# A change to a kernel

A Trainium2 kernel in raw Bass. Each change is traced through the code before it is run; then its result is given, and at the end why.

## The inputs

From the reference program:

~~~python
kernel_name = 'mk_recurrent_d1_jaxref_r2_9886c4'
_drawn_inputs = setup_inputs
def setup_inputs(seed: int=0):
    np.random.seed(seed)
    _w = jnp.asarray
    def _L0_attn_setup():
        import jax, jax.numpy as jnp
        import numpy as np
        D_MODEL = 512
        NUM_HEADS = 16
        HEAD_DIM = D_MODEL // NUM_HEADS
        THETA = 10000.0
        B, T = (4, 1024)
        def _cos_sin(seq_len, head_dim, theta):
            freqs = 1.0 / theta ** (jnp.arange(0, head_dim, 2, dtype=jnp.float32) / head_dim)
            t = jnp.arange(seq_len, dtype=jnp.float32)
            angles = jnp.outer(t, freqs)
            return jnp.concatenate([jnp.cos(angles), jnp.sin(angles)], axis=-1)
        def _apply_rope(x, cos_sin):
            x1 = x[..., 0::2]
            x2 = x[..., 1::2]
            half = x.shape[-1] // 2
            cos = cos_sin[:, :half]
            sin = cos_sin[:, half:]
            out = jnp.stack([x1 * cos - x2 * sin, x1 * sin + x2 * cos], axis=-1)
            return out.reshape(x.shape)
        key = jax.random.key(seed)
        k1, k2, k3 = jax.random.split(key, 3)
        x = jax.random.normal(k1, (B, T, D_MODEL), dtype=jnp.float32)
        W_qkv = jax.random.normal(k2, (3 * D_MODEL, D_MODEL), dtype=jnp.float32) * D_MODEL ** (-0.5)
        W_out = jax.random.normal(k3, (D_MODEL, D_MODEL), dtype=jnp.float32) * D_MODEL ** (-0.5)
        return {'x': x, 'W_qkv': W_qkv, 'W_out': W_out}
    _L0_attn_in = _L0_attn_setup()
    def _L0_ffn_setup():
        import jax, jax.numpy as jnp
        import numpy as np
        EMBED = 512
        NUM_EXPERTS = 8
        TOP_K = 2
        key = jax.random.key(seed)
        ks = jax.random.split(key, 6)
        scale = EMBED ** (-0.5)
        return {'x': jax.random.normal(ks[0], (4, 2048, EMBED), jnp.float32), 'router_w': jax.random.normal(ks[1], (EMBED, NUM_EXPERTS), jnp.float32) * scale, 'router_b': jnp.zeros((NUM_EXPERTS,), jnp.float32), 'we_gate': jax.random.normal(ks[2], (NUM_EXPERTS, EMBED, EMBED), jnp.float32) * scale, 'we_up': jax.random.normal(ks[3], (NUM_EXPERTS, EMBED, EMBED), jnp.float32) * scale, 'we_down': jax.random.normal(ks[4], (NUM_EXPERTS, EMBED, EMBED), jnp.float32) * scale}
    _L0_ffn_in = _L0_ffn_setup()
    _d = {'L0_attn_x': _L0_attn_in['x'], 'L0_attn_W_qkv': _L0_attn_in['W_qkv'], 'L0_attn_W_out': _L0_attn_in['W_out'], 'L0_ffn_router_w': _L0_ffn_in['router_w'], 'L0_ffn_router_b': _L0_ffn_in['router_b'], 'L0_ffn_we_gate': _L0_ffn_in['we_gate'], 'L0_ffn_we_up': _L0_ffn_in['we_up'], 'L0_ffn_we_down': _L0_ffn_in['we_down']}
    _x0 = _d['L0_attn_x']
    _d['L0_attn_x'] = jax.random.normal(jax.random.fold_in(jax.random.key(seed), 1), (4, 2048, 512), dtype=_x0.dtype)
    del _x0
    return _d
def setup_inputs(seed=0):
    import zlib
    import numpy as np
    out = dict(_drawn_inputs(seed))
    spreads = {'L0_ffn_router_b': (0.0, 0.643)}
    factors = {}
    for name, (base, spread) in spreads.items():
        noise = np.random.default_rng([zlib.crc32(name.encode()), seed]).standard_normal(out[name].shape)
        drawn = base * np.exp(spread * noise) if base else spread * noise
        out[name] = jnp.asarray(drawn.astype(out[name].dtype))
    for name, factor in factors.items():
        out[name] = (out[name] * factor).astype(out[name].dtype)
    return out
~~~

## The kernel

This version passes the check below. Parts that the changes do not touch are left out, as marked.

~~~python
import concourse.bass as bass
from concourse import mybir
from contextlib import ExitStack
B, T, D = 4, 2048, 512
H, DH = 16, 32
E = 8
P = 128
NTOK = B * T
KD = D // P
CH = 512
TPC = CH // P
NCH = NTOK // CH
CPB = T // CH
NT = NTOK // P
QUAD = P // DH
NG = H // QUAD
NIT = B * NG
BLK = 256
# ... lines 19 to 25 left out
UP = 1
PASSES = ((0, 0), (0, 1), (1, 0))
def build(nc, x, wqkvT, woutT, rwT, rb, wg, wu, wd, cos, sin, cmask, cmaskT, identb, ident, cst, out):
# ... lines 29 to 31 left out
    def dram(name, shape, dt):
        return nc.dram_tensor(name, shape, dt, kind="Internal").ap()
# ... lines 34 to 40 left out
    def scope(ctx, stage, sems=None):
        def sb(name, shape, dt):
            return ctx.enter_context(nc.sbuf_tensor(f"{stage}_{name}", shape, dt))
        def ps(name):
            return ctx.enter_context(nc.psum_tensor(f"{stage}_{name}", [P, 512], f32))
        def sem(name):
            s = ctx.enter_context(nc.semaphore(f"{stage}_{name}"))
            if sems is not None:
                sems.append(s)
            return s
        return sb, ps, sem
    with top:
        sb, _, _ = scope(top, "kept")
# ... lines 54 to 64 left out
def project(nc, scope, x, wqkvT, rwT, rb, cos, sin, ident, ident_sb, logits, qk_d, v_d, xn_d):
# ... lines 66 to 68 left out
    with ExitStack() as ctx:
        sems = []
        sb, ps, sem = scope(ctx, "project", sems)
# ... lines 72 to 76 left out
        with ExitStack() as c2:
            sb2, _, sem2 = scope(c2, "split")
# ... lines 79 to 84 left out
            def _(sp):
# ... lines 86 to 92 left out
            def _(dve):
# ... lines 94 to 118 left out
        tp = [ps(f"transposed{n}") for n in range(2)]
        qkp = [ps(f"qk_half{n}") for n in range(4)]
        vp = [ps(f"v_psum{n}") for n in range(2)]
# ... lines 122 to 141 left out
        def _(sp):
            for s in sems:
                sp.sem_inc(s, UP)
            for c in range(2):
                sp.dma_start(xin[c][:, :, :], rows(x, c)).then_inc(x_in[c], 16)
            with sp.Fori(0, B) as b:
                for c, j, _, _ in chunks(b):
                    sp.wait_ge(normed, (c + 1) * TPC + UP)
                    sp.sem_inc(moved_on, 1)
                    sp.dma_start(xin[j % 2][:, :, :], rows(x, c + 2)).then_inc(x_in[j % 2], 16)
                    for r in range(NPAIR):
                        q, m = c * NPAIR + r, r % 2
                        sp.wait_ge(r_hi, q * 2 + 2 + UP)
                        sp.sem_inc(moved_on, 1)
                        sp.wait_ge(r_lo[0], q + 1 + UP)
                        sp.sem_inc(moved_on, 1)
                        sp.wait_ge(r_lo[1], q + 1 + UP)
                        sp.sem_inc(moved_on, 1)
# ... lines 160 to 169 left out
        def _(dve):
            nc.vector.memset(eps[:, :], EPS).then_inc(eps_set, 1)
            def statistics(c, b, j):
# ... lines 173 to 177 left out
                dve.sem_inc(passed, 1)
                for t in range(TPC):
                    nc.vector.bn_aggr(mv[:, n, t, :], stats[:, n, t, :]).then_inc(agg, 1)
            def normalise(c, b, j, first=False):
# ... lines 182 to 188 left out
                for t in range(TPC):
                    nc.vector.tensor_scalar(xn[n][:, t, :], xin[n][:, t, :], mv[:, n, t, 0:1],
                                            rstd[:, n, t:t + 1], ALU.subtract, ALU.mult).then_inc(normed, 1)
# ... lines 192 to 205 left out
            with dve.Fori(0, B) as b:
                for c, j, b1, j1 in chunks(b):
# ... lines 208 to 211 left out
                    for r in range(NPAIR):
                        q, m = c * NPAIR + r, r % 2
                        dve.wait_ge(rots, (q - 1 if r else q) * 2 + UP)
                        for h, factors in ((0, (cs, sn)), (1, (sn, cs))):
                            dve.wait_ge(qk_full, q * 2 + h + 1 + UP)
                            for half in range(2):
                                nc.vector.tensor_tensor(prod[:, m, h, half, :], qkp[2 * m + h][:, :],
                                                        factors[half], ALU.mult).then_inc(prods, 1)
# ... lines 220 to 229 left out
        def _(pool):
            with pool.Fori(0, B) as b:
                for c, j, _, _ in chunks(b):
                    for r in range(NPAIR):
# ... lines 234 to 241 left out
                        nc.gpsimd.tensor_tensor(rot[:, 1, :], prod[:, m, 0, 1, :], prod[:, m, 1, 1, :],
                                                ALU.add).then_inc(rots, 1)
# ... lines 244 to 247 left out
        def _(act):
# ... lines 249 to 294 left out
        def _(pe):
            def turn(c, j, k):
# ... lines 297 to 302 left out
                for t in range(TPC):
                    last = nc.tensor.transpose(tp[k % 2][:, t * P:(t + 1) * P],
                                               xn[j % 2][:, t, k * P:(k + 1) * P], ident_sb[:, :])
                last.then_inc(tr, 1)
            for k in range(KD):
                turn(0, 0, k)
            with pe.Fori(0, B) as b:
                for c, j, b1, j1 in chunks(b):
# ... lines 311 to 313 left out
                    for t in range(TPC):
                        pe.wait_ge(v_cp, c * TPC + max(0, t - 1) + UP)
                        for m, (k, (a, w2)) in enumerate([(k, p) for k in range(KD) for p in PASSES]):
                            last = nc.tensor.matmul(vp[t % 2][:, :], xT[n][a][:, k, t * P:(t + 1) * P],
                                                    w[w2][:, k, 2 * D:3 * D], start=m == 0, stop=m == 3 * KD - 1)
                        last.then_inc(v_full, 1)
                    pe.wait_ge(v_cp, c * TPC + TPC - 1 + UP)
                    for m, (k, (a, w2)) in enumerate([(k, p) for k in range(KD) for p in PASSES]):
                        last = nc.tensor.matmul(vp[0][0:E, :], rw[w2][:, k, :], xT[n][a][:, k, :],
                                                start=m == 0, stop=m == 3 * KD - 1)
                    last.then_inc(rt_full, 1)
                    for r in range(NPAIR):
                        for h in range(2):
                            pe.wait_ge(prods, (c * NPAIR + (r - 1 if r >= 2 else 0)) * 4 + UP)
                            col = (2 * r + h) * P
                            for m, (k, (a, w2)) in enumerate([(k, p) for k in range(KD) for p in PASSES]):
                                last = nc.tensor.matmul(qkp[2 * (r % 2) + h][:, :], w[w2][:, k, col:col + P],
                                                        xT[n][a][:, k, :], start=m == 0, stop=m == 3 * KD - 1)
                            last.then_inc(qk_full, 1)
                            if (r, h) == (0, 1):
                                pe.wait_ge(lt_cp, c + 1 + UP)
                                pe.sem_inc(passed, 1)
                                for u in range(TPC):
                                    last = nc.tensor.transpose(vp[0][:, u * E:(u + 1) * E],
                                                               lt[:, n, u * P:(u + 1) * P], ident_sb[0:E, 0:E])
                                last.then_inc(rt_full, 1)
# ... lines 340 to 365 left out
def route(nc, scope, cst, ident_sb, logits, pos, wts, padpos, blk_e):
    f32 = mybir.dt.float32
    ALU, ACT, AX = mybir.AluOpType, mybir.ActivationFunctionType, mybir.AxisListType.X
    with ExitStack() as ctx:
        sb, ps, sem = scope(ctx, "route")
# ... lines 371 to 395 left out
        be = sb("block_expert", [1, NBLK], f32)
        cnt = ps("count_psum")
# ... lines 398 to 404 left out
        def _(sp):
# ... lines 406 to 408 left out
        def _(dve):
# ... lines 410 to 417 left out
            for n, src in enumerate((logits, m3)):
# ... lines 419 to 421 left out
                link(v.scalar_tensor_tensor(out=t3[:, :, :], in0=t3[:, :, :], scalar=-float(E), in1=iota,
                                            op0=ALU.mult, op1=ALU.add))
                link(v.tensor_reduce(idx[:, :], t3[:, :, :], AX, ALU.min))
                link(v.tensor_scalar(idx[:, :], idx[:, :], float(E), None, ALU.add))
                first = idx[:, :].rearrange("p (t o) -> p t o", o=1).to_broadcast([P, NT, E])
                link(v.tensor_tensor(hot[n][:, :, :], iota, first, ALU.is_equal))
                if n == 0:
                    link(v.scalar_tensor_tensor(out=m3[:, :, :], in0=hot[0][:, :, :], scalar=-3.0e38,
                                                in1=logits[:, :, :], op0=ALU.mult, op1=ALU.add))
# ... lines 431 to 433 left out
            link(v.tensor_scalar(wts[:, 1, :], ex[:, :], 1.0, None, ALU.add))
            link(v.reciprocal(wts[:, 0, :], wts[:, 1, :]))
            link(v.tensor_tensor(wts[:, 1, :], ex[:, :], wts[:, 0, :], ALU.mult))
            link(v.tensor_tensor(both[:, :, :].rearrange("p e t -> p t e"), hot[0][:, :, :], hot[1][:, :, :],
                                 ALU.add))
            link(v.tensor_tensor_scan(upto[:, :, :].rearrange("p e t -> p (e t)"), cs[:, C_RUN:C_LESS],
                                      both[:, :, :].rearrange("p e t -> p (e t)"), 0.0, ALU.mult, ALU.add))
# ... lines 441 to 446 left out
            link(v.tensor_reduce(nb[:, :], over[:, :, :], AX, ALU.add))
            link(v.tensor_tensor_scan(nbe[:, :], ones[:, 0:E], nb[:, :], 0.0, ALU.mult, ALU.add))
            link(v.tensor_tensor(start[:, :], nbe[:, :], nb[:, :], ALU.subtract))
            link(v.tensor_scalar(start[:, :], start[:, :], float(BLK), None, ALU.mult))
            link(v.tensor_tensor(row[:, :, :], upto[:, :, :], both[:, :, :], ALU.subtract))
            link(v.tensor_tensor(rest[:, :], start[:, :], cnt[:, 0:E], ALU.add))
            link(v.tensor_tensor(row[:, :, :], row[:, :, :], per_expert(rest[:, :], NT), ALU.add))
            for n in range(2):
                link(v.tensor_tensor(t3[:, :, :], hot[n][:, :, :], row[:, :, :].rearrange("p e t -> p t e"),
                                     ALU.mult))
                link(v.tensor_reduce(posf[:, n, :], t3[:, :, :], AX, ALU.add))
            link(v.tensor_copy(pos[:, :, :], posf[:, :, :]))
            link(v.tensor_scalar(pad[:, :], nb[:, :], float(BLK), None, ALU.mult))
            link(v.tensor_tensor(pad[:, :], pad[:, :], tot[:, :], ALU.subtract))
            link(v.tensor_scalar(rest[:, :], pad[:, :], -1.0, float(BLK), ALU.mult, ALU.add))
            link(v.tensor_tensor_scan(rest_to[:, :], ones[:, 0:E], rest[:, :], 0.0, ALU.mult, ALU.add))
            link(v.tensor_tensor(tail[:, :], rest_to[:, :], rest[:, :], ALU.subtract))
            link(v.tensor_tensor(tail[:, :], tail[:, :], pad[:, :], ALU.subtract))
            link(v.tensor_scalar(rest[:, :], nbe[:, :], float(BLK), None, ALU.mult))
            link(v.tensor_scalar(tail[:, :], tail[:, :], rest[:, E - 1:E], None, ALU.add))
            link(v.tensor_tensor(start[:, :], start[:, :], tot[:, :], ALU.add))
            r2 = cs[:, C_ROW:C_BLK].rearrange("p (o h) -> p o h", o=1).to_broadcast([P, E, 2])
            link(v.tensor_tensor(used[:, :, :], per_expert(pad[:, :], 2), r2, ALU.is_gt))
            link(v.tensor_tensor(inside[:, :, :], per_expert(start[:, :], 2), r2, ALU.add))
            link(v.tensor_tensor(outside[:, :, :], per_expert(tail[:, :], 2), r2, ALU.add))
            link(v.tensor_tensor(inside[:, :, :], inside[:, :, :], outside[:, :, :], ALU.subtract))
            link(v.tensor_tensor(inside[:, :, :], inside[:, :, :], used[:, :, :], ALU.mult))
            link(v.tensor_tensor(inside[:, :, :], inside[:, :, :], outside[:, :, :], ALU.add))
# ... lines 475 to 478 left out
            link(v.tensor_reduce(be[:, :], bc[:, :, :], AX, ALU.add))
# ... lines 480 to 482 left out
        def _(act):
# ... lines 484 to 486 left out
        def _(pe):
# ... lines 488 to 540 left out
def attend(nc, scope, qk_d, v_d, xn_d, attn_d, xs_d, cmask, cmaskT, identb, cst, ident_sb, pos, padpos):
# ... lines 542 to 545 left out
    SR, TR, PR, AR = 3, 3, 12, 4
# ... lines 547 to 549 left out
    at, count = {}, {}
    for step in first + [step for step in plan if step[1] < len(units)]:
        ring = {"S": "s", "M": "t", "T": "t", "F": "t"}.get(step[0])
        for key in (step[0], ring):
            if key:
                at[key, step] = count.get(key, 0)
                count[key] = at[key, step] + 1
# ... lines 557 to 562 left out
    with ExitStack() as ctx:
        sems = []
        sb, ps, sem = scope(ctx, "attend", sems)
# ... lines 566 to 587 left out
        sp_ = [ps(f"s_psum{n}") for n in range(SR)]
        tp_ = [ps(f"t_psum{n}") for n in range(TR)]
        o_ps, z_ps = ps("o_psum"), ps("z_psum")
        cst_in, set_up = sem("constants_in"), sem("set_up")
        kv_in, q_in = [sem(f"kv_in{n}") for n in range(2)], [sem(f"q_in{n}") for n in range(2)]
        s_full, s_used = sem("s_full"), sem("s_used")
# ... lines 594 to 603 left out
        def after(it, per, step, key):
            return it * per + at[key, step] + 1 + UP
# ... lines 606 to 608 left out
        def _(sp):
            for s in sems:
                sp.sem_inc(s, UP)
            sp.sem_inc(ot_done, CPB)
# ... lines 613 to 632 left out
            with sp.Fori(0, NIT // 2) as i:
                for n in range(2):
                    it = 2 * i + n
                    nxt = (it + 1) % NIT
                    for c in range(CPB):
                        last = ("T", units.index((c, QUAD - 1)), TPC * (c + 1) - 1)
                        sp.wait_ge(t_full, after(it, NTS, last, "t"))
                        sp.sem_inc(moved_on, 1)
                        if c == 1:
                            sp.wait_ge(v_done, it * NV + UP)
                            sp.sem_inc(moved_on, 1)
# ... lines 644 to 646 left out
                        sp.sem_inc(moved_on, 1)
# ... lines 648 to 653 left out
        def sum_of_pair(index):
            _, n, k = next(s for s in plan if s[0] == "A" and at["A", s] == index)
            return "Z", n, k
        @block.gpsimd
        def _(pool):
            nc.gpsimd.memset(zero[:, :], 0.0).then_inc(zeroed, 1)
            pool.wait_ge(zeroed, 1 + UP)
            with pool.Fori(0, NIT) as it:
                for step in plan:
                    kind, n, k = step
                    if kind == "A":
                        a, b = at["T", ("T", n, 2 * k)], at["T", ("T", n, 2 * k + 1)]
                        mine = at["A", step]
# ... lines 667 to 672 left out
                        nc.gpsimd.tensor_tensor(pair[:, mine % AR, :], pt[:, a % PR, :], pt[:, b % PR, :], ALU.add)\
                            .then_inc(paired, 1)
                    elif kind == "O":
# ... lines 676 to 678 left out
                        nc.gpsimd.tensor_tensor(ot[:, n, :], of[:, :], zf[:, n, :], ALU.mult).then_inc(ot_done, 1)
                    elif kind == "X":
# ... lines 681 to 688 left out
                        elif phase == 1:
                            pool.wait_ge(idx_in, it * (FT + 1) + n // 4 + 2 + UP)
                            pool.wait_ge(x_in, (tile + 1) * 16)
                            pool.sem_inc(passed, 1)
# ... lines 693 to 700 left out
                        elif phase == 3:
                            pool.wait_ge(sc_out, (tile + 1) * 32)
                            pool.sem_inc(passed, 1)
                            if n == 3:
                                pool.wait_ge(pads_out, (it + 1) * 16)
                                pool.sem_inc(passed, 1)
        @block.vector
        def _(dve):
# ... lines 709 to 714 left out
            def run(base, part):
                for it, step in steps(base, part):
                    kind, n, k = step
                    if kind == "S":
# ... lines 719 to 721 left out
                        dve.wait_ge(s_full, after(it, NS, step, "s"))
                        nc.vector.tensor_reduce(mx[:, n % 2, t, piece:piece + 1], sp_[at["s", step] % SR][:, 0:w],
# ... lines 724 to 736 left out
                        nc.vector.tensor_scalar(parts[:, :, KQ], m4[:, n % 2, :], -1.0, None, ALU.mult)\
                            .then_inc(m_hi, 1)
                        dve.wait_ge(m_hi, done)
                        nc.vector.scalar_tensor_tensor(out=rest[:, n % 2, :], in0=m4[:, n % 2, :], scalar=-1.0,
                                                       in1=parts[:, :, KQ], op0=ALU.mult, op1=ALU.subtract)\
# ... lines 742 to 755 left out
        def _(act):
            def run(base, part):
                for it, step in steps(base, part):
                    kind, n, k = step
                    c = units[n][0]
                    if kind == "T":
                        nv = at["T", step]
                        off = max(0, k - TPC * c) * P
                        before = next((s for s in plan if s[0] == "T" and at["T", s] == nv - PR), None)
                        if before is None:
                            act.wait_ge(z_done, it * NZ + UP)
                        else:
                            _, bn, bk = before
# ... lines 769 to 775 left out
                        nc.scalar.activation(pt[:, nv % PR, 0:CH - off], tp_[at["t", step] % TR][:, 0:CH - off],
                                             ACT.Exp, scale=SCALE).then_inc(t_used, 1)
                    elif kind == "M":
                        c, h = units[n]
                        act.wait_ge(t_full, after(it, NTS, step, "t"))
                        nc.scalar.activation(qt[c % 2][KQ:KM, h, :], tp_[at["t", step] % TR][KQ:KM, :], ACT.Copy)\
                            .then_inc(t_used, 1)
                    elif kind == "F":
                        act.wait_ge(ot_done, (it + 1) * CPB + n + UP)
                        act.wait_ge(t_full, after(it, NTS, step, "t"))
                        nc.scalar.activation(of[:, :], tp_[at["t", step] % TR][:, :], ACT.Copy).then_inc(t_used, 1)
# ... lines 787 to 795 left out
                    elif kind == "C":
# ... lines 797 to 800 left out
                        for t in range(TPC):
                            cols = slice(t * P, (t + 1) * P)
                            last = nc.scalar.activation(zf[h * DH:(h + 1) * DH, c, cols],
                                                        z_ps[t * DH:(t + 1) * DH, cols], ACT.Copy)
                        last.then_inc(z_cp, 1)
# ... lines 806 to 809 left out
        def _(pe):
            pe.wait_ge(cst_in, 4 * 16 + UP)
            pe.wait_ge(set_up, 6 + UP)
            def run(turns, half, part):
                for kind, n, k in part:
# ... lines 815 to 819 left out
                    if kind == "S":
# ... lines 821 to 826 left out
                        pe.wait_ge(s_used, ring_free(it, NS, at["s", step], SR))
                        dst = sp_[at["s", step] % SR]
# ... lines 829 to 831 left out
                        nc.tensor.matmul(dst[:, 0:w], qt[c % 2][0:KQ, h, t * P:(t + 1) * P],
                                         kk[0:KQ, h, piece * CH:piece * CH + w], start=piece < c, stop=True,
                                         skip_group_check=True).then_inc(s_full, 1)
                    elif kind == "M":
                        pe.wait_ge(m_done, it * NU + n + 1 + UP)
                        pe.wait_ge(t_used, ring_free(it, NTS, at["t", step], TR))
                        for t in range(TPC):
                            last = nc.tensor.matmul(tp_[at["t", step] % TR][:, t * P:(t + 1) * P],
                                                    mneg[n % 2][:, t, :], idb[:, :], start=True, stop=True)
                        last.then_inc(t_full, 1)
                    elif kind == "T":
                        if k == 0:
                            pe.wait_ge(t_used, after(it, NTS, ("M", n, 0), "t"))
                        pe.wait_ge(t_used, ring_free(it, NTS, at["t", step], TR))
                        off = max(0, k - TPC * c) * P
                        dst = tp_[at["t", step] % TR]
# ... lines 848 to 854 left out
                    elif kind == "V":
# ... lines 856 to 864 left out
                        nc.tensor.matmul(dst[g * DH:(g + 1) * DH, off:CH], vv[:, k, h * DH:(h + 1) * DH],
                                         pt[:, at["T", ("T", n, k)] % PR, 0:CH - off], start=c > 0 and k < QUAD,
                                         stop=k >= TPC * (c + 1) - QUAD, skip_group_check=True)\
                            .then_inc(v_done, 1)
                    elif kind == "Z":
                        dst = z_ps
                        npair = 2 * c
                        if k < npair:
                            pe.wait_ge(paired, after(it, NA, ("A", n, k), "A"))
                            off, src = 0, pair[:, at["A", ("A", n, k)] % AR, :]
                        else:
                            kb = k - npair + TPC * c
                            off = (k - npair) * P
                            src = pt[:, at["T", ("T", n, kb)] % PR, :]
                        if k == 0:
                            pe.wait_ge(z_cp, it * NU + n + UP)
                        for t in range(off // P, TPC):
                            g, cols = slice(t * DH, (t + 1) * DH), slice(t * P, (t + 1) * P)
                            last = nc.tensor.matmul(dst[g, cols], ones[:, :], src[:, t * P - off:(t + 1) * P - off],
                                                    start=k == 0, stop=k == sums_of(n) - TPC + t,
                                                    skip_group_check=True)
                        last.then_inc(z_done, 1)
                    elif kind == "F":
                        pe.wait_ge(o_cp, it * NU + (n + 1) * QUAD + UP)
                        pe.wait_ge(t_used, ring_free(it, NTS, at["t", step], TR))
                        for hh in range(QUAD):
                            last = nc.tensor.matmul(tp_[at["t", step] % TR][hh * DH:(hh + 1) * DH, :], sel[:, :],
                                                    o_ev[:, hh, :], start=True, stop=True)
                        last.then_inc(t_full, 1)
# ... lines 894 to 897 left out
def experts(nc, scope, wg, wu, wd, xs_d, ys_d, ident_sb, blk_e):
# ... lines 899 to 903 left out
    with ExitStack() as ctx:
        sems = []
        sb, ps, sem = scope(ctx, "experts", sems)
# ... lines 907 to 910 left out
        gate = [sb(f"gate{n}", [P, BLK], f32) for n in range(2)]
# ... lines 912 to 914 left out
        tps = [ps(f"x_psum{n}") for n in range(2)]
        gps, ups = [ps(f"gate_psum{n}") for n in range(2)], [ps(f"up_psum{n}") for n in range(2)]
        yps = [ps(f"y_psum{n}") for n in range(2)]
# ... lines 918 to 927 left out
        def _(sp):
            for s in sems:
                sp.sem_inc(s, UP)
# ... lines 931 to 940 left out
            with sp.Fori(0, NBLK // 2) as i:
                for n in range(2):
# ... lines 943 to 945 left out
                    sp.sem_inc(moved_on, 1)
                    load_rows(nxt, 1 - n)
                    for m in range(3):
                        sp.wait_ge(w_lo, b * PARTS + (m + 1) * KD + UP)
                        sp.sem_inc(moved_on, 1)
# ... lines 951 to 974 left out
        def _(pool):
# ... lines 976 to 983 left out
        def _(dve):
# ... lines 985 to 987 left out
            with dve.Fori(0, NBLK // 2) as i:
                for n in range(2):
                    b = 2 * i + n
                    dve.wait_ge(h_lo, b * KD + UP)
                    for f in range(KD):
                        dve.wait_ge(g_act, b * KD + f + 1 + UP)
                        nc.vector.tensor_tensor(hid[:, f, :], ups[f % 2][:, 0:BLK], gate[f % 2][:, :], ALU.mult)\
# ... lines 995 to 1003 left out
        def _(act):
# ... lines 1005 to 1007 left out
            with act.Fori(0, NBLK // 2) as i:
                for n in range(2):
                    b = 2 * i + n
                    act.wait_ge(y_full, b * RT + UP)
                    for f in range(KD):
                        act.wait_ge(gu, b * KD + f + 1 + UP)
                        nc.scalar.activation(gate[f % 2][:, :], gps[f % 2][:, 0:BLK], ACT.Silu).then_inc(g_act, 1)
                        if f < KD - 1:
                            high_part(act, b + 1, 1 - n, f * PPF)
                        act.wait_ge(h_mul, b * KD + f + 1 + UP)
                        nc.scalar.activation(hp[n][0][:, f, :], hid[:, f, :], ACT.Copy).then_inc(h_hi, 1)
                        if f < KD - 1:
                            for q in range(f * PPF + 1, (f + 1) * PPF):
                                high_part(act, b + 1, 1 - n, q)
                        if f == KD - 2:
                            rows_high(act, b + 1, 1 - n)
                    for q in range(PARTS - PPF, PARTS):
                        high_part(act, b + 1, 1 - n, q)
                    act.wait_ge(y_out[n], i * 16 + UP)
                    for t in range(RT):
                        act.wait_ge(y_full, b * RT + t + 1 + UP)
                        nc.scalar.activation(y[n][:, t, :], yps[t % 2][:, :], ACT.Copy).then_inc(y_cp, 1)
                    act.wait_ge(y_cp, (b + 1) * RT + UP)
                    act.dma_start(ys_d[bass.ds(b * BLK, BLK), :].rearrange("(t p) d -> p t d", p=P), y[n][:, :, :])\
                       .then_inc(y_out[n], 16)
            for n in range(2):
                act.wait_ge(y_out[n], NBLK // 2 * 16 + UP)
        @block.tensor
        def _(pe):
            def turn(b, n, count):
                pe.wait_ge(x_in[n], count * 16 + UP)
                pe.wait_ge(x_lo, b * 2 + UP)
                for k in range(KD):
                    for t in range(RT):
                        col = (k % 2) * BLK + t * P
                        last = nc.tensor.transpose(tps[k // 2][:, col:col + P],
                                                   xr[n][:, t, k * P:(k + 1) * P], ident_sb[:, :])
                    if k % 2:
                        last.then_inc(tr, 1)
            turn(0, 0, 1)
            with pe.Fori(0, NBLK // 2) as i:
                for n in range(2):
                    b = 2 * i + n
                    pe.wait_ge(x_lo, (b + 1) * 2 + UP)
                    pe.wait_ge(w_lo, b * PARTS + 2 * KD + UP)
                    for f in range(KD):
                        pe.wait_ge(h_mul, b * KD + (f - 1 if f >= 2 else 0) + UP)
                        for m, dst in ((0, gps[f % 2]), (1, ups[f % 2])):
                            for s, (k, (a, w2)) in enumerate([(k, p) for k in range(KD) for p in PASSES]):
                                last = nc.tensor.matmul(dst[:, 0:BLK], wp[n][w2][:, m, k, f * P:(f + 1) * P],
                                                        xT[n][a][:, k, :], start=s == 0, stop=s == 3 * KD - 1)
                        last.then_inc(gu, 1)
                        if f == KD - 2:
                            turn(b + 1, 1 - n, i + 1 + n)
                    pe.wait_ge(w_lo, (b + 1) * PARTS + UP)
                    pe.wait_ge(y_cp, b * RT + UP)
                    for ks in (range(KD - 1), range(KD - 1, KD)):
                        for t in range(RT):
                            for k in ks:
                                if t == 0:
                                    pe.wait_ge(h_lo, b * KD + k + 1 + UP)
                                for s, (a, w2) in enumerate(PASSES):
                                    last = nc.tensor.matmul(yps[t][:, :], hp[n][a][:, k, t * P:(t + 1) * P],
                                                            wp[n][w2][:, 2, k, :], start=k == 0 and s == 0,
                                                            stop=k == KD - 1 and s == len(PASSES) - 1)
                            if k == KD - 1:
                                last.then_inc(y_full, 1)
def combine(nc, scope, x, woutT, attn_d, ys_d, pos, wts, out):
    f32, i32 = mybir.dt.float32, mybir.dt.int32
    ALU, ACT = mybir.AluOpType, mybir.ActivationFunctionType
    with ExitStack() as ctx:
        sems = []
        sb, ps, sem = scope(ctx, "combine", sems)
        sem0 = scope(ctx, "combine_pool")[2]
        wo = sb("wo", [P, NG, D], f32)
        at = [sb(f"attn_chunk{n}", [P, NG, CH], f32) for n in range(2)]
        xr = [sb(f"x_chunk{n}", [P, TPC, D], f32) for n in range(2)]
        y1 = [sb(f"first_choice{n}", [P, TPC, D], f32) for n in range(2)]
        y2 = [sb(f"second_choice{n}", [P, TPC, D], f32) for n in range(2)]
        gate = [sb(f"moe_gate{n}", [P, TPC, D], f32) for n in range(2)]
# ... lines 1088 to 1103 stand in the diff
                sp.sem_inc(s, UP)
            sp.dma_start(wo[:, :, :], woutT.rearrange("(k p) o -> p k o", p=P)).then_inc(w_in, 16)
# ... lines 1106 to 1113 stand in the diff
                                 .rearrange("g p t -> p g t")).then_inc(in_[n], 16)
                    sp.dma_start(xr[n][:, :, :], x[bass.ds(c * CH, CH), :].rearrange("(t p) d -> p t d", p=P))\
                      .then_inc(in_[n], 16)
        @block.gpsimd
        def _(pool):
# ... lines 1119 to 1125 stand in the diff
                    for t in range(TPC):
                        for m, y in ((0, y1), (1, y2)):
                            nc.gpsimd.indirect_dma_start(y[n][:, t, :], None, ys_d[:, :],
                                                         bass.IndirectOffsetOnAxis(ap=ix[n][:, m, t:t + 1], axis=0),
                                                         bounds_check=NSLOT - 1).then_inc(got[n], 16)
        @block.vector
        def _(dve):
            with dve.Fori(0, NCH // 2) as i:
                for n in range(2):
                    c = 2 * i + n
                    nc.vector.tensor_copy(wt[n][:, :, :], wts[:, :, bass.ds(c * TPC, TPC)]).then_inc(wt_cp, 1)
                    dve.wait_ge(wt_cp, c + 1 + UP)
                    dve.wait_ge(got[n], (i + 1) * 2 * TPC * 16)
                    for t in range(TPC):
                        nc.vector.tensor_scalar(y1[n][:, t, :], y1[n][:, t, :], wt[n][:, 0, t:t + 1], None,
                                                ALU.mult).then_inc(y_w, 1)
                    for t in range(TPC):
# ... lines 1143 to 1169 stand in the diff
                act.wait_ge(o_out[n], NCH // 2 * 16 + UP)
        @block.tensor
        def _(pe):
            pe.wait_ge(w_in, 16 + UP)
            with pe.Fori(0, NCH // 2) as i:
# ... lines 1175 to 1186 stand in the diff
    import numpy as np
    from concourse import bacc
    from concourse.bass_utils import run_bass_kernel_spmd
    def arr(a):
        return np.asarray(a)
    wt = arr(L0_attn_W_qkv).T
    qk = wt[:, :2 * D].reshape(D, 2, 2, H // 2, DH // 2, 2).transpose(0, 1, 2, 5, 3, 4).reshape(D, 2 * D)
    wqkvT = np.ascontiguousarray(np.concatenate([qk, wt[:, 2 * D:]], axis=1))
    freqs = (1.0 / np.float32(10000.0) ** (np.arange(0, DH, 2, dtype=np.float32) / np.float32(DH))).astype(np.float32)
    angles = np.outer(np.arange(T, dtype=np.float32), freqs).astype(np.float32)
    cos = np.ascontiguousarray(np.tile(np.cos(angles).T, (H // 2, 1)))
    sin = np.ascontiguousarray(np.tile(np.sin(angles).T, (H // 2, 1)))
    r = np.arange(P)
    bf = ml_dtypes.bfloat16
    arrays = {
        "x": arr(L0_attn_x).reshape(NTOK, D),
        "wqkvT": wqkvT,
        "woutT": np.ascontiguousarray(arr(L0_attn_W_out).T),
        "rwT": arr(L0_ffn_router_w),
        "rb": arr(L0_ffn_router_b).reshape(E, 1),
        "wg": arr(L0_ffn_we_gate),
        "wu": arr(L0_ffn_we_up),
        "wd": arr(L0_ffn_we_down),
        "cos": cos,
        "sin": sin,
        "cmask": np.where(r[None, :] > r[:, None], NEG, 0).astype(bf),
        "cmaskT": np.where(r[:, None] > r[None, :], NEG, 0).astype(bf),
        "identb": np.eye(P).astype(bf),
        "ident": np.eye(P, dtype=np.float32),
        "cst": constants(),
    }
    nc = bacc.Bacc("TRN2", target_bir_lowering=False, num_devices=1)
    args, maps = [], {}
    for name, a in arrays.items():
        maps["in_" + name] = a
        args.append(nc.dram_tensor("in_" + name, a.shape, mybir.dt.from_np(a.dtype), kind="ExternalInput").ap())
    res = nc.dram_tensor("out_rows", (NTOK, D), mybir.dt.float32, kind="ExternalOutput").ap()
    build(nc, *args, res)
    r = run_bass_kernel_spmd(nc, [maps], core_ids=[0])
    return r.results[0]["out_rows"].reshape(B, T, D)
~~~

## The check

Each version is built for the chip and then run in the instruction-level simulator with its race detector on. The run must end, and the outputs must be finite and agree with the reference within bounds. A version can fail by a data race, a semaphore race, a deadlock, NaN or inf, wrong values, a read of memory that it has not written, or a refusal by the build. The simulator fills memory that was never written with NaN and refuses most reads of bytes that still belong to an earlier tile.

## Change 1, to the kernel above

~~~diff
--- before.py
+++ after.py
@@ -1088,16 +1088,21 @@
         res = [sb(f"result{n}", [P, TPC, D], f32) for n in range(2)]
         ix = [sb(f"row_index{n}", [P, 2, TPC], i32) for n in range(2)]
         wt = [sb(f"weights{n}", [P, 2, TPC], f32) for n in range(2)]
-        sps = [ps(f"s_psum{n}") for n in range(TPC)]
+        sps = [[ps(f"s_psum{n}_{t}") for t in range(TPC)] for n in range(2)]
         w_in = sem("wo_in")
         in_ = [sem(f"chunk_in{n}") for n in range(2)]
         passed = sem("passed")
         idx, got = sem("index_copied"), [sem0(f"gathered{n}") for n in range(2)]
-        wt_cp, y_w, mix, act_d, s_full, s_mul, add = (sem("weights_copied"), sem("weighted"), sem("mixed"), sem("gated"),
-                                                      sem("s_full"), sem("s_times_gate"), sem("added"))
+        wt_cp, y_w = sem("weights_copied"), sem("weighted")
+        mix, act_d, s_full, s_mul, add = ([sem(f"{name}{n}") for n in range(2)] for name in (
+            "mixed", "gated", "s_full", "s_times_gate", "added"))
         o_out = [sem(f"out_stored{n}") for n in range(2)]
         moved_on = sem("moved_on")
         block = ctx.enter_context(nc.Block())
+        def tiles(i, t=TPC - 1):
+            return i * TPC + t + 1 + UP
+        def free(i):
+            return i * TPC + UP
         @block.sync
         def _(sp):
             for s in sems:
@@ -1106,8 +1111,8 @@
             with sp.Fori(0, NCH // 2) as i:
                 for n in range(2):
                     c = 2 * i + n
-                    sp.wait_ge(s_full, (c - n if n == 0 else c - 1) * TPC + UP)
-                    sp.wait_ge(add, (c - n if n == 0 else c - 1) * TPC + UP)
+                    sp.wait_ge(s_full[n], free(i))
+                    sp.wait_ge(add[n], free(i))
                     sp.sem_inc(moved_on, 1)
                     batch, at_t = c // CPB, (c % CPB) * CH
                     sp.dma_start(at[n][:, :, :], attn_d[bass.ds(batch * NG, NG), :, bass.ds(at_t, CH)]
@@ -1119,7 +1124,7 @@
             with pool.Fori(0, NCH // 2) as i:
                 for n in range(2):
                     c = 2 * i + n
-                    pool.wait_ge(mix, (c - n if n == 0 else c - 1) * TPC + UP)
+                    pool.wait_ge(mix[n], free(i))
                     nc.gpsimd.tensor_copy(ix[n][:, :, :], pos[:, :, bass.ds(c * TPC, TPC)]).then_inc(idx, 1)
                     pool.wait_ge(idx, c + 1 + UP)
                     pool.sem_inc(passed, 1)
@@ -1143,27 +1148,27 @@
                         dve.wait_ge(y_w, c * TPC + t + 1 + UP)
                         nc.vector.scalar_tensor_tensor(out=gate[n][:, t, :], in0=y2[n][:, t, :],
                                                        scalar=wt[n][:, 1, t:t + 1], in1=y1[n][:, t, :],
-                                                       op0=ALU.mult, op1=ALU.add).then_inc(mix, 1)
+                                                       op0=ALU.mult, op1=ALU.add).then_inc(mix[n], 1)
                     dve.wait_ge(in_[n], (i + 1) * 32 + UP)
                     dve.wait_ge(o_out[n], i * 16 + UP)
                     for t in range(TPC):
-                        dve.wait_ge(act_d, c * TPC + t + 1 + UP)
-                        dve.wait_ge(s_full, c * TPC + t + 1 + UP)
-                        nc.vector.tensor_tensor(res[n][:, t, :], sps[t][:, :], gate[n][:, t, :], ALU.mult)\
-                            .then_inc(s_mul, 1)
+                        dve.wait_ge(act_d[n], tiles(i, t))
+                        dve.wait_ge(s_full[n], tiles(i, t))
+                        nc.vector.tensor_tensor(res[n][:, t, :], sps[n][t][:, :], gate[n][:, t, :], ALU.mult)\
+                            .then_inc(s_mul[n], 1)
                     for t in range(TPC):
-                        dve.wait_ge(s_mul, c * TPC + t + 1 + UP)
+                        dve.wait_ge(s_mul[n], tiles(i, t))
                         nc.vector.tensor_tensor(res[n][:, t, :], res[n][:, t, :], xr[n][:, t, :], ALU.add)\
-                            .then_inc(add, 1)
+                            .then_inc(add[n], 1)
         @block.scalar
         def _(act):
             with act.Fori(0, NCH // 2) as i:
                 for n in range(2):
                     c = 2 * i + n
                     for t in range(TPC):
-                        act.wait_ge(mix, c * TPC + t + 1 + UP)
-                        nc.scalar.activation(gate[n][:, t, :], gate[n][:, t, :], ACT.Silu).then_inc(act_d, 1)
-                    act.wait_ge(add, (c + 1) * TPC + UP)
+                        act.wait_ge(mix[n], tiles(i, t))
+                        nc.scalar.activation(gate[n][:, t, :], gate[n][:, t, :], ACT.Silu).then_inc(act_d[n], 1)
+                    act.wait_ge(add[n], tiles(i))
                     act.dma_start(out[bass.ds(c * CH, CH), :].rearrange("(t p) d -> p t d", p=P), res[n][:, :, :])\
                        .then_inc(o_out[n], 16)
             for n in range(2):
@@ -1175,12 +1180,12 @@
                 for n in range(2):
                     c = 2 * i + n
                     pe.wait_ge(in_[n], (i + 1) * 32 + UP)
+                    pe.wait_ge(s_mul[n], free(i))
                     for t in range(TPC):
-                        pe.wait_ge(s_mul, c * TPC + UP)
                         for k in range(NG):
-                            last = nc.tensor.matmul(sps[t][:, :], at[n][:, k, t * P:(t + 1) * P], wo[:, k, :],
+                            last = nc.tensor.matmul(sps[n][t][:, :], at[n][:, k, t * P:(t + 1) * P], wo[:, k, :],
                                                     start=k == 0, stop=k == NG - 1)
-                        last.then_inc(s_full, 1)
+                        last.then_inc(s_full[n], 1)
 def kernel(L0_attn_x, L0_attn_W_qkv, L0_attn_W_out, L0_ffn_router_w, L0_ffn_router_b, L0_ffn_we_gate,
            L0_ffn_we_up, L0_ffn_we_down):
     import ml_dtypes
~~~

### Trace

**Step 1. The diff, hunk by hunk.**
- Allocations: `sps` grows from 4 PSUM tensors to `sps[n][t]`, 8 tensors of `[P, 512]` f32. `mix, act_d, s_full, s_mul, add` become pairs indexed by `n`. Helpers `tiles` and `free` are added.
- SP: load waits become `s_full[n]` and `add[n]` at `free(i)`.
- Pool: the gather wait becomes `mix[n]` at `free(i)`.
- DVE: all five semaphores take `[n]`; the product reads `sps[n][t]`.
- ACT: `mix[n]`, `act_d[n]`, `add[n]`.
- PE: one wait `s_mul[n] >= free(i)` before the `t` loop; matmuls write `sps[n][t]` and raise `s_full[n]`.

**Step 2. Do eight PSUM tensors fit?** Each tensor is 512 * 4 = 2048 bytes per partition, one bank. Eight make 16 KiB, and the Trainium skill's PSUM page gives 8 banks per partition, so all are used with none left. Is anything else alive then? The outer scope is taken as `sb, _, _ = scope(top, "kept")`, without `ps`. `experts` allocates 2 `tps`, 2 `gps`, 2 `ups` and 2 `yps`, also eight, within its own `with ExitStack() as ctx:`, as do `project` and `attend`. Eight fit in a stage while the kept scope is open.

**Step 3. Names and starting values.** The generator yields five lists of two, matching five targets. PSUM names `s_psum0_0` to `s_psum1_3` are distinct, and so are `mixed0`, `mixed1` and the rest. All ten semaphores come from `sem`, so they enter `sems` and `for s in sems: sp.sem_inc(s, UP)` raises each to 1. `tiles(i, t)` is 4i + t + 2; `tiles(i)` is 4i + 5; `free(i)` is 4i + 1. Every printed use of the five names carries `[n]`. The semaphore count grows by five, to 22 in this stage.

**Step 4. SP loads.** NCH is 16, so `i` runs from 0 to 7. At i=0, both `n` wait for 1, met by SP's own increment. Could PE have raised `s_full[1]` earlier? PE first needs `in_[1] >= 33`, whose DMAs SP issues after this wait. At i=1, n=0, SP waits for `s_full[0] >= 5` and `add[0] >= 5`: the four tiles of chunk 0 are multiplied and added. The old code also waited for chunk 1; is that needed? The DMAs overwrite `at[0]` and `xr[0]`, whose last readers are chunk 0's matmuls and adds. Chunk 1 uses `at[1]` and `xr[1]`. At i=7 the value is 29 = 7 * 4 + 1, seven chunks of that parity. No load reaches a buffer still being read.

`in_[n]` gets 32 per chunk. The next pair on it follows PE's and DVE's waits on the previous pair, since `s_full[n]` and `add[n]` come after those waits. An intermediate count cannot mix two chunks.

**Step 5. Pool gathers.** `pool.wait_ge(mix[n], free(i))` guards `ix[n]`, `y1[n]` and `y2[n]`. At i=1, n=0 the value 5 means all four `scalar_tensor_tensor` of chunk 0 are complete; they read `y1[0]` and `y2[0]`, and they follow `dve.wait_ge(got[n], 128)`, so the gathers reading `ix[0]` are finished too. Chunk 1 may still be gathering, but into index 1 buffers on `got[1]`. `got[n]` is fed by one chunk of eight gathers, 8 * 16 = 128, before DVE waits, and the next eight follow `mix[n]`. At most two chunks of gathers are in flight, as earlier. `idx` remains a plain Pool counter with a wait after each increment.

**Step 6. Can SP's starting increment be confused with an engine's?** For `mix[1]`: ACT waits for 2 at i=0, t=0. Might two DVE increments meet it with SP's missing? DVE raises `mix[1]` only after `got[1]`, Pool gathers into `y1[1]` only after `mix[1] >= 1`, and at that moment only SP can have supplied that 1. Splitting the semaphore kept a Pool wait on each half, so this order holds for both.

For `act_d[0]`: ACT's first increment is not itself ordered after SP's increment of `act_d[0]`, which stands later in the list than `mix`. Does the waiter care? DVE passes `dve.wait_ge(in_[n], (i + 1) * 32 + UP)` first, and those DMAs are issued after every starting increment. So by the time DVE tests for 2, SP's part is present. `s_full[n]`, `s_mul[n]` and `add[n]` are raised only behind `in_[n]`.

**Step 7. DVE through a chunk.** Chunk 2 (i=1, n=0): `gate[0]` is rewritten. Its former readers are chunk 0's Silu, covered by DVE's earlier `act_d[0]` waits, and chunk 0's multiplies, covered by the `s_mul[0]` waits. `wt[0]` is rewritten at the chunk's head; its readers in chunk 0 finished before ACT passed `mix[0]`, and DVE waited on `act_d[0]` from that. The product at t=2 waits for `act_d[0] >= 8` and `s_full[0] >= 8`: 4 from chunk 0, 3 from this chunk, 1 from SP. It reads one PSUM and one SBUF operand, which is legal. `res[0]` is guarded by `o_out[0] >= 17`. The add waits for `s_mul[0]` at the same tile number. The last trip's values, 4 * 7 + 3 + 2 = 33, are reached exactly.

**Step 8. ACT.** `add[n] >= tiles(i)` is 5 at i=0, all four adds, before the store of `res[n]`. Later additions to `add[0]` need chunk 2's `act_d[0]`, which ACT raises after this wait.

**Step 9. PE and banks.** Is one `s_mul[n]` wait per chunk enough? `free(i)` already asks for all 4i products of that parity, so every `sps[n][t]` is drained: at i=1, 5 means four reads of chunk 0. PE may now write chunk 1 while DVE reads chunk 0, but those are banks of the other `n`. Within a chunk, DVE reads tile `t` after `s_full[n]` while PE writes tile `t + 1`, a different bank. The skill's PSUM collision rule is per bank and quadrant, so they are apart. Each bank holds one group, opened with `start=k == 0`, so no second group clears its bits. The semaphore sits on the matmul, which the skill says completes in program order.

**Step 10. Does any cycle of waits exist?** PE for chunk c needs SP's load and products of c-2. SP needs PE and DVE of c-2. Pool needs DVE of c-2. DVE needs Pool, ACT and PE of c, and the store of c-2. ACT needs DVE of c. Every dependence points to the same chunk's earlier stage or to c-2, so there is no cycle. At c=0 and c=1 the starting increments satisfy all backward waits.

**Step 11. Weighing.** No fault was found. The riskiest new access is PE writing `sps[1 - n]` beside DVE's read of `sps[n]`; reuse of a bank is closed by `pe.wait_ge(s_mul[n], free(i))`. The eight-bank allocation fits exactly. The forecast is that the version passes.

Verdict before the run: it passes the check (chance of passing: 93 in 100).

### Result

The version passed the check.

## Why change 1 passed

A near version failed with a semaphore race:

~~~text
SemaphoreRace: DVE (I-13065) increments semaphore 197:combine_mixed from 8 to 9 and is not ordered after Pool (I-13643)'s wait for it >= 5, which can be met by SP (I-12855) (incremented it to 5) and also by this update: on hardware the wait may pass after either.
~~~

From that version to this one (the hunks that bear on the fault; 2 others are left out):

~~~diff
--- before.py
+++ after.py
@@ -1089,31 +1089,29 @@
         ix = [sb(f"row_index{n}", [P, 2, TPC], i32) for n in range(2)]
         wt = [sb(f"weights{n}", [P, 2, TPC], f32) for n in range(2)]
-        sps = [ps(f"s_psum{n}") for n in range(2 * TPC)]
+        sps = [[ps(f"s_psum{n}_{t}") for t in range(TPC)] for n in range(2)]
         w_in = sem("wo_in")
         in_ = [sem(f"chunk_in{n}") for n in range(2)]
         passed = sem("passed")
         idx, got = sem("index_copied"), [sem0(f"gathered{n}") for n in range(2)]
-        wt_cp, y_w, mix, act_d, s_full, s_mul, add = (sem("weights_copied"), sem("weighted"), sem("mixed"), sem("gated"),
-                                                      sem("s_full"), sem("s_times_gate"), sem("added"))
+        wt_cp, y_w = sem("weights_copied"), sem("weighted")
+        mix, act_d, s_full, s_mul, add = ([sem(f"{name}{n}") for n in range(2)] for name in (
+            "mixed", "gated", "s_full", "s_times_gate", "added"))
         o_out = [sem(f"out_stored{n}") for n in range(2)]
         moved_on = sem("moved_on")
         block = ctx.enter_context(nc.Block())
-        per_tile = (mix, s_full, s_mul, add)
-        def tiles(c, t=TPC - 1):
-            return (c + 1) * TPC + t + 1 + UP
-        def free(c):
-            return c * TPC + UP
+        def tiles(i, t=TPC - 1):
+            return i * TPC + t + 1 + UP
+        def free(i):
+            return i * TPC + UP
         @block.sync
         def _(sp):
             for s in sems:
                 sp.sem_inc(s, UP)
-            for s in per_tile:
-                sp.sem_inc(s, TPC)
             sp.dma_start(wo[:, :, :], woutT.rearrange("(k p) o -> p k o", p=P)).then_inc(w_in, 16)
             with sp.Fori(0, NCH // 2) as i:
                 for n in range(2):
                     c = 2 * i + n
-                    sp.wait_ge(s_full, free(c))
-                    sp.wait_ge(add, free(c))
+                    sp.wait_ge(s_full[n], free(i))
+                    sp.wait_ge(add[n], free(i))
                     sp.sem_inc(moved_on, 1)
                     batch, at_t = c // CPB, (c % CPB) * CH
@@ -1127,5 +1125,5 @@
                 for n in range(2):
                     c = 2 * i + n
-                    pool.wait_ge(mix, free(c))
+                    pool.wait_ge(mix[n], free(i))
                     nc.gpsimd.tensor_copy(ix[n][:, :, :], pos[:, :, bass.ds(c * TPC, TPC)]).then_inc(idx, 1)
                     pool.wait_ge(idx, c + 1 + UP)
@@ -1151,16 +1149,16 @@
                         nc.vector.scalar_tensor_tensor(out=gate[n][:, t, :], in0=y2[n][:, t, :],
                                                        scalar=wt[n][:, 1, t:t + 1], in1=y1[n][:, t, :],
-                                                       op0=ALU.mult, op1=ALU.add).then_inc(mix, 1)
+                                                       op0=ALU.mult, op1=ALU.add).then_inc(mix[n], 1)
                     dve.wait_ge(in_[n], (i + 1) * 32 + UP)
                     dve.wait_ge(o_out[n], i * 16 + UP)
                     for t in range(TPC):
-                        dve.wait_ge(act_d, c * TPC + t + 1 + UP)
-                        dve.wait_ge(s_full, tiles(c, t))
-                        nc.vector.tensor_tensor(res[n][:, t, :], sps[n * TPC + t][:, :], gate[n][:, t, :], ALU.mult)\
-                            .then_inc(s_mul, 1)
+                        dve.wait_ge(act_d[n], tiles(i, t))
+                        dve.wait_ge(s_full[n], tiles(i, t))
+                        nc.vector.tensor_tensor(res[n][:, t, :], sps[n][t][:, :], gate[n][:, t, :], ALU.mult)\
+                            .then_inc(s_mul[n], 1)
                     for t in range(TPC):
-                        dve.wait_ge(s_mul, tiles(c, t))
+                        dve.wait_ge(s_mul[n], tiles(i, t))
                         nc.vector.tensor_tensor(res[n][:, t, :], res[n][:, t, :], xr[n][:, t, :], ALU.add)\
-                            .then_inc(add, 1)
+                            .then_inc(add[n], 1)
         @block.scalar
         def _(act):
~~~

The easiest break was Pool's reuse of the gather buffers: a wait on a counter that starts above zero must not be reachable by a second set of increments that is ordered neither after the wait nor after the increments it counted.

In the near version both parities shared `mix`. SP raised it by `UP`, then by `TPC` through `sp.sem_inc(s, TPC)`, to 5. Pool's `pool.wait_ge(mix, free(c))` asks 5 at c=1. SP's 1 + 4 meets that, but so do SP's 1 and chunk 0's four DVE increments. Nothing orders those increments after Pool's chunk 1 wait or after SP's `TPC` increment, since chunk 0 needs only its own gathers, whose wait for 1 is met by SP's `UP` alone. The message says this: DVE's increment "from 8 to 9", the fourth after 5, against Pool's wait ">= 5" that SP met.

Here `mix[n]` is split and the `TPC` seed is gone. Pool's first wait on each half is `free(0)` = 1, which only SP can supply: DVE raises `mix[n]` after `got[n]`, hence after gathers Pool issues behind that wait. At i=1 Pool asks 5, which takes SP's 1 and all four increments of that parity's first chunk. The next increment needs gathers issued after this wait.

The rule, that a wait may not also be met by an increment ordered neither after it nor after the increments it counted, is the one whose breach the message reports.

The trace in hindsight. Step 6 decided it, asking whether DVE increments could meet a `mix[1]` wait "with SP's missing" and answering that "Splitting the semaphore kept a Pool wait on each half"; step 5 gave the later value, 5. Step 10 is false in "Every dependence points to the same chunk's earlier stage or to c-2": each engine's program order also ties chunk c to c-1, and its list for DVE omits SP's load through `in_[n]`. All these still point backward, so no cycle follows. Step 2's outer scopes rest partly on left-out lines; the pass settles that eight banks fit and that the names build. It does not settle the chip, which was not run.

To carry over. When a shared counter that starts with a seed guards double-buffered reuse, check for each wait whether the seed and the other parity's increments can both reach its value, with those increments ordered neither after the wait nor after the seed; one counter per buffer, with the consumer's wait ahead of the next increments, closed it here.
